# A change to a kernel

A Trainium2 kernel in raw Bass for eight cores. Each change is traced through the code before it is run; then its result is given, and at the end why.

## The inputs

From the reference program:

~~~python
kernel_name = 'mk_seq_preln_d1_jaxref_2048_46e308'
~~~

The reference program's inputs, by name, type and shape, before any split over the cores:

~~~text
L0_attn_x: float32 [4, 4096, 2048]
L0_attn_Wq: float32 [2048, 2048]
L0_attn_Wk: float32 [2048, 2048]
L0_attn_Wv: float32 [2048, 2048]
L0_attn_Wo: float32 [2048, 2048]
L0_attn_norm_w: float32 [2048]
L0_ffn_gate_w: float32 [8, 2048]
L0_ffn_w1: float32 [8, 1024, 2048]
L0_ffn_w2: float32 [8, 2048, 1024]
L0_ffn_w3: float32 [8, 1024, 2048]
L0_ffn_ws1: float32 [1024, 2048]
L0_ffn_ws2: float32 [2048, 1024]
L0_ffn_ws3: float32 [1024, 2048]
~~~

## The kernel

This version passes the check below. Parts that the changes do not touch are left out, as marked.

~~~python
from collections import deque
import numpy as np
import concourse.bass as bass
import concourse.mybir as mybir
from concourse.bass_utils import run_bass_kernel_spmd
from concourse.alu_op_type import AluOpType as OP
F32 = mybir.dt.float32
BF16 = mybir.dt.bfloat16
I32 = mybir.dt.int32
U32 = mybir.dt.uint32
AF = mybir.ActivationFunctionType
AX = mybir.AxisListType
# ... lines 13 to 17 left out
NX = 8
SLOTS = NX * CAP
# ... lines 20 to 26 left out
BLOCKS += [(e, CAP // 128, [(0, 256), (256, CAP - 256)]) for e in range(NX)]
# ... lines 28 to 45 left out
AUSE = [ABUF[:_a].count(ABUF[_a]) for _a in range(24)]
MIXES = ((), (0,), (1, 2), (3,), (4, 5), (6,), (7, 8), (9,))
QH = [(0, 0), (1, 0), (0, 1), (1, 1), (0, 2), (1, 2), (2, 0), (2, 1), (2, 2), (3, 0), (3, 1), (3, 2),
      (4, 0), (4, 1), (0, 3), (4, 2)]
for _h in range(3, H):
    QH += [(1, _h), (2, _h), (3, _h)] + ([(0, _h + 1)] if _h + 1 < H else []) + [(4, _h)]
NG = len(QH)
SLOT = {qh: g for g, qh in enumerate(QH)}
NT = [4 if q else 3 for q, h in QH]
NS = [4 if q in (1, 2, 3) else 3 for q, h in QH]
ON, PH, TC = [], [], []
_at = {}
_on = _tc = 0
for _g, (_q, _h) in enumerate(QH):
    PH.append(_at.get(_h))
    TC.append(_tc)
    _tc += NS[_g]
# ... lines 63 to 69 stand in the diff
for _g in range(15, NG):
# ... lines 71 to 77 stand in the diff
WVUSE = ((1, 3, 5, 7), (0, 2, 4, 6))
# ... lines 79 to 85 stand in the diff
CPY = {}
for _j in range(24):
# ... lines 88 to 94 stand in the diff
COPIES = [("wo", i) for i in range(16)] + sorted(CPY, key=CPY.get)
COPY_AT = {g: [] for g in range(NG)}
for _i, _c in enumerate(COPIES):
    COPY_AT[COPY0 + _i * (SLOT[2, 15] - COPY0) // len(COPIES)].append(_c)
LATE = ((1, 2), (3, 4), (6,))
def t_count(g, n):
    return TC[g] + n + 1
def own(g):
# ... lines 103 to 108 stand in the diff
    units = VAT.get(g, ())
    return units[len(v_first(g)):]
def ln_index(q, i):
    return i if q == 0 else 3 + (q - 1) * 4 + i
def ln_tile(L):
    return (0, L) if L < 3 else (1 + (L - 3) // 4, (L - 3) % 4)
class Kernel:
    def __init__(self):
        nc = self.nc = bass.Bass("TRN2", target_bir_lowering=False)
        din = lambda n, s: nc.dram_tensor(n, s, F32, kind="ExternalInput").ap()
        self.x_own = din("x_own", [TOK, D])
        self.x_pre = din("x_pre", [PRE, D])
        self.wq_t = din("wq_t", [H, 128, D])
# ... lines 122 to 137 left out
        at = lambda n, s, dt, o: nc.alloc_sbuf_tensor_at(n, s, dt, offset=SB0 + o)
# ... lines 139 to 149 left out
        self.wq = [at("wq%d" % i, [128, D], BF16, 179200 + 4096 * i) for i in range(2)] + [self.wq3]
# ... lines 151 to 155 left out
        self.th = at("th", [128, 512], BF16, o)
# ... lines 157 to 160 left out
        self.kT = at("kT", [128, 512], BF16, o + 10368)
# ... lines 162 to 182 left out
        self.lg = at("lg", [128, 8], F32, o + 3872)
        self.mx = at("mx", [128, 8], F32, o + 3904)
        self.ix = at("ix", [128, 8], U32, o + 3936)
        self.ex = at("ex", [128, 8], F32, o + 3968)
        self.rt = at("rt", [128, 16], F32, o + 4000)
        self.m12 = at("m12", [128, 2, 8], F32, o + 4064)
        self.mr = at("mr", [128, 2, 8], F32, o + 4128)
        self.sel = at("sel", [128, 8], BF16, o + 4192)
        self.cnt = at("cnt", [128, 8], F32, o + 4224)
        self.r8 = at("r8", [128, 8], F32, o + 4256)
        self.idx = at("idx", [128, 16, 2], I32, o + 4288)
        self.wts = at("wts", [128, 16, 2], F32, o + 4416)
# ... lines 195 to 201 stand in the diff
        self.g0 = [at("g0_%d" % i, [128, 8, 512], BF16, p) for i, p in enumerate((114688, 122880))]
        self.xg = [at("xg%d" % i, [128, 16, CAP], BF16, 20480 * i) for i in range(2)]
        self.xst = [at("xst%d" % i, [128, D], BF16, 40960 + 4096 * i) for i in range(5)]
        self.gb = at("gb", [128, 8, CAP], BF16, 114688)
        self.eos = [at("eos%d" % i, [128, D], BF16, p) for i, p in enumerate((124928, 131072))]
        self.sil = [at("sil%d" % i, [128, 512], BF16, o + 1024 + 1024 * i) for i in range(2)]
        self.s3x = [at("s3x%d" % i, [128, 4, D], BF16, p) for i, p in enumerate((0, 40960))]
        self.g3 = [at("g3_%d" % i, [128, 8, 512], BF16, p) for i, p in enumerate((20480, 28672))]
        gg = [at("gg%d" % i, [128, D], BF16, p)
              for i, p in enumerate((16384, 36864, 57344, 114688, 118784, 61440))]
        self.gg = [gg[0:2], gg[2:4], gg[4:6]]
        self.acc = [self.y1[0], self.y1[1]]
# ... lines 214 to 223 left out
        self.ps = nc.alloc_psum_tensor("ps", [128, 8, 512], F32)
# ... lines 225 to 255 left out
        self.t_k = sem("t_k")
# ... lines 257 to 265 left out
        self.a_kT = sem("a_kT")
# ... lines 267 to 269 left out
        self.a_sq = sem("a_sq")
        self.v_mask = sem("v_mask")
# ... lines 272 to 277 left out
        self.v_qt = sem("v_qt")
        self.v_T = sem("v_T")
# ... lines 280 to 322 left out
        self.banks = deque([(0, None), (1, None), (2, None)])
        self.bank = {}
# ... lines 325 to 331 left out
    def tiles(self, t, nt):
        return self.part(t, 0, [[128, nt], [64, 2], [1, 64]])
    def pbf(self, b):
        return self.ps[:, b, :].bitcast(BF16)
    def take(self, t, key, freed):
        b, cond = self.banks.popleft()
        if cond:
            t.wait_ge(cond[0], cond[1])
        self.banks.append((b, freed))
        self.bank[key] = b
        return b
    def pe_ln(self, t, L):
        q, i = ln_tile(L)
        t.wait_ge(self.v_xn1, L + 1)
        for hf in range(2):
            b = self.take(t, ("ln", L, hf), (self.a_ln, 2 * L + hf + 1))
            for k in range(8):
                ins = t.transpose(self.pbf(b)[:, k * 128:(k + 1) * 128],
                                  self.xp[L % NSTG][:, (8 * hf + k) * 128:(8 * hf + k + 1) * 128],
                                  self.iden[:, :])
            ins.then_inc(self.t_ln, 1)
    def x_of(self, q):
        return self.xT[q - 1] if q else self.xpT
    def pe_k(self, t, g):
        q, h = QH[g]
        w = 512 if q else PRE
        t.wait_ge(self.d_wk[WBUF[h]], 16 * WUSE[h])
        t.wait_ge(self.a_ln, 2 * (ln_index(q, 3 if q else 2) + 1))
        b = self.take(t, ("k", g), (self.a_th1, g + 1))
        for k in range(16):
# ... lines 362 to 377 stand in the diff
        n = VN[u]
        m = 1 if (q, a) == (0, 1) else 2
        w, c = WVBUF[j], WVUSE[WVBUF[j]].index(j)
        t.wait_ge(self.a_ln, 2 * (ln_index(q, 2 * a + m - 1) + 1))
        b = self.take(t, ("v", n), (self.a_v, n + 1))
        for i in range(m):
            r = (2 * a + i) * 128
            for k in range(16):
                if i == 0 and k % 8 == 0:
                    t.wait_ge(self.d_wv[w][k // 8], 16 * (c + 1))
                ins = t.matmul(self.ps[:, b, i * 256:(i + 1) * 256], self.x_of(q)[:, k, r:r + 128],
                               self.wv[w][:, k * 256:(k + 1) * 256], start=(k == 0), stop=(k == 15))
        ins.then_inc(self.t_v, 1)
# ... lines 391 to 394 left out
    def pe_wo(self, t, n, dg, f0=0, f1=16):
        if f0 == 0:
            t.wait_ge(self.a_sq, own(SLOT[n // 4 + 1, 15]))
            self.take(t, ("wo", n, dg), (self.v_y1, 4 * n + dg + 1))
        b = self.bank["wo", n, dg]
# ... lines 400 to 408 left out
    def pe_x2(self, t, n, take):
        t.wait_ge(self.v_xn2, n + 1)
        for hf in range(2):
            b = take(t, ("x2", n, hf), (self.a_x2, 2 * n + hf + 1))
            for k in range(8):
                ins = t.transpose(self.pbf(b)[:, k * 128:(k + 1) * 128],
# ... lines 415 to 417 left out
    def pe_gate(self, t, n, take):
        t.wait_ge(self.a_x2, 2 * n + 2)
        b = take(t, ("gate", n), (self.v_lg, n + 1))
# ... lines 421 to 424 left out
    def pe_rank(self, t, n, take):
        t.wait_ge(self.v_sel, n + 1)
        b = take(t, ("rank", n), (self.v_cnt, n + 1))
# ... lines 428 to 430 left out
    def pe_left(self, t, step, take):
        if step == 1:
            self.pe_gate(t, 14, take)
        elif step == 2:
            self.pe_x2(t, 15, take)
        elif step == 3:
            self.pe_rank(t, 14, take)
            self.pe_gate(t, 15, take)
        elif step == 6:
            self.pe_rank(t, 15, take)
    def pe_ss(self, t, g):
        q, h = QH[g]
        t.wait_ge(self.a_sq, own(g))
        if own(g) == 64:
            t.wait_ge(self.a_rc, 1)
        for i in range(4):
            c = 4 * (q - 1) + i
            ins = t.matmul(self.ps[:, 7, c:c + 1], self.sq[:, i * 128:(i + 1) * 128], self.ones[:, 0:1],
                           start=(own(g) == 1 and i == 0), stop=(h == 15), skip_group_check=True)
# ... lines 450 to 459 stand in the diff
        t.wait_ge(self.v_qt, own(g))
        if own(g) > 1:
            t.wait_ge(self.v_mask, own(g) - 1)
        for i in range(4):
            c = i * 128
            ins = t.matmul(self.ps[:, 3, c:c + 128], self.kd[:, c:c + 128],
                           self.qt[own(g) % 2][:, c:c + 128], start=True, stop=True)
        ins.then_inc(self.t_sc, 1)
    def pe_u(self, t, g):
        q, h = QH[g]
        t.wait_ge(self.a_kT, g + 1)
        t.wait_ge(self.a_v, VN[h // 2, q, 1] + 1)
        if g:
            t.wait_ge(self.v_T, TC[g])
        for i in range(NS[g]):
            ins = t.matmul(self.ps[:, 5, i * 128:(i + 1) * 128], self.kT[:, i * 128:(i + 1) * 128],
                           self.v_tile(g, i), start=True, stop=True)
        ins.then_inc(self.t_u, 1)
    def pe_o(self, t, g):
        t.wait_ge(self.v_mask, own(g))
        t.wait_ge(self.a_sp, 4 * own(g))
        if own(g) > 1:
            t.wait_ge(self.a_sq, own(g) - 1)
        for i in range(4):
            c = i * 128
            t.matmul(self.ps[:, 6, c:c + 128], self.v_tile(g, i), self.scb[:, c:c + 128],
                     start=True, stop=False)
            ins = t.matmul(self.ps[:, 6, c:c + 128], self.Sp[:, c:c + 128],
                           self.qt[own(g) % 2][:, c:c + 128], start=False, stop=True)
# ... lines 489 to 507 stand in the diff
                self.pe_wo(t, 0, 0, 0, 12)
            if before:
                self.pe_o(t, g - 1)
            for u in v_first(g):
# ... lines 512 to 540 stand in the diff
                if (n, dg) == (0, 3):
                    self.pe_o(t, NG - 1)
                if (n, dg) == (1, 0):
                    self.pe_ss(t, NG - 1)
                if n == 0 and dg == 0:
                    t.wait_ge(self.d_cst, 32)
                if dg == 0 and n >= 2:
                    self.pe_gate(t, n - 2, self.take)
                if dg == 3 and n >= 2:
                    self.pe_rank(t, n - 2, self.take)
                if dg == 3 and n >= 1:
                    self.pe_x2(t, n - 1, self.take)
        self.pe_ffn(t)
        t.wait_ge(self.v_flag, 1)
        r = t.value_load(self.flag[0:1, 0:1])
        with t.If(r > CAP):
            self.pe_general(t)
    def pe_xg(self, t, e):
        for j in range(5):
            n = 5 * e + j
            t.wait_ge(self.d_xst[j], 16 * (e + 1))
            for hf in range(2):
                b = self.take(t, ("xg", n, hf), (self.v_xg if hf else self.a_xg, n + 1))
                for k in range(8):
                    ins = t.transpose(self.pbf(b)[:, k * 128:(k + 1) * 128],
                                      self.xst[j][:, (8 * hf + k) * 128:(8 * hf + k + 1) * 128],
                                      self.iden[:, :])
            ins.then_inc(self.t_xg, 1)
    def pe_ffn(self, t):
        self.banks.appendleft((7, (self.a_rc, 2)))
        for b in range(NB):
# ... lines 572 to 589 stand in the diff
                    self.pe_fifth(t, b, False)
    def pe_hidden(self, t, b, splits):
        if 0 < b < NB - 1:
            t.wait_ge(self.a_xg, 5 * b)
            t.wait_ge(self.v_xg, 5 * b)
        for ic in range(8):
            for wh in range(2):
                c = 24 * b + 2 * ic + wh
                t.wait_ge(self.d_wr[c % NRING], 16 * (c // NRING + 1))
                for s, (off, w) in enumerate(splits):
                    n = HN[b, ic, s]
                    if b == 0 and ic == 0 and wh == 0:
# ... lines 602 to 604 left out
                    bk = self.take(t, (wh, b, ic, s), (self.v_g, n) if wh else (self.a_sil, n))
# ... lines 606 to 608 left out
                    for k in range(16):
                        if b == 0:
                            rhs = self.s0x[s][:, :, k * 128:(k + 1) * 128]
                        elif b < NB - 1:
# ... lines 613 to 618 left out
            if b == 0 and ic < 3:
                for step in LATE[ic]:
                    self.pe_left(t, step, self.take)
# ... lines 622 to 638 left out
    def pe_y(self, t, b, tt, dg):
# ... lines 640 to 642 left out
        elif b < NB - 1:
# ... lines 644 to 647 left out
        bk = self.take(t, ("y", b, tt, dg), freed)
# ... lines 649 to 657 left out
    def pe_fifth(self, t, b, some):
        for dg in range(4):
# ... lines 660 to 663 left out
            bk = self.take(t, ("y", b, 4, dg), (self.v_eo, m) if dg % 2 else (self.a_eo, m))
# ... lines 665 to 667 left out
    def pe_general(self, t):
        ps = self.ps
        t.wait_ge(self.f_go, 1)
        n = 0
        for e in range(NX):
# ... lines 673 to 697 left out
    def act_ln(self, a, L):
        q, i = ln_tile(L)
        for hf in range(2):
            a.wait_ge(self.t_ln, 2 * L + hf + 1)
            b = self.bank["ln", L, hf]
            a.copy(self.x_of(q)[:, 8 * hf:8 * hf + 8, i * 128:(i + 1) * 128],
                   self.pbf(b).rearrange("p (k t) -> p k t", t=128)).then_inc(self.a_ln, 1)
    def act_rs(self, a, tiles):
        for L in tiles:
            a.wait_ge(self.v_ag1, L + 1)
            a.activation(self.mvp[:, L, 2:3], self.mvp[:, L, 1:2], AF.Ln, bias=EPS_LN).then_inc(self.a_tmp, 1)
            self.na_tmp += 1
        a.wait_ge(self.a_tmp, self.na_tmp)
        for L in tiles:
            a.activation(self.mvp[:, L, 3:4], self.mvp[:, L, 2:3], AF.Exp, scale=-0.5).then_inc(self.a_rs1, 1)
# ... lines 713 to 726 left out
    def act_v(self, a, u):
        j, q, p = u
        n = VN[u]
        m = 1 if (q, p) == (0, 1) else 2
        r = (4 * q - 1 if q else 0) + 2 * p
        if j >= 2 and q == 0:
            a.wait_ge(self.t_u, SLOT[0, 2 * j - 3] + 1)
        elif j >= 2:
            a.wait_ge(self.t_o, own(SLOT[q, 2 * j - 3]))
        a.wait_ge(self.t_v, n + 1)
        a.copy(self.v[j % 2][:, r:r + m, :],
               self.ps[:, self.bank["v", n], 0:256 * m].rearrange("p (i e) -> p i e", e=256)
               ).then_inc(self.a_v, 1)
    def act_gates(self, a, g):
        a.wait_ge(self.a_th1, g + 1)
        if g:
            a.wait_ge(self.v_scan, g)
        src = self.tiles(self.th, NT[g])
        a.activation(self.halves(self.AB, 1, 520, NT[g]), src, AF.Tanh, scale=0.25, bias=0.25)
        a.activation(self.halves(self.AB, 261, 520, NT[g]), src, AF.Exp, scale=-0.5,
                     bias=-0.5).then_inc(self.a_w, 1)
    def act_th1(self, a, g):
        w = 128 * NT[g]
        a.wait_ge(self.t_k, g + 1)
# ... lines 751 to 754 left out
        a.activation(self.th[:, 0:w], self.ps[:, self.bank["k", g], 0:w], AF.Tanh,
                     scale=0.5).then_inc(self.a_th1, 1)
    def act_ob(self, a, g):
        q, h = QH[g]
        a.wait_ge(self.t_o, own(g))
        if own(g) > 1:
            a.wait_ge(self.t_ss, own(g) - 1)
        if (q, h) == (1, 4):
            a.wait_ge(self.t_ln, 2 * NX1)
        if (q, h) == (1, 13):
            a.wait_ge(self.d_zero, 16 * (SLOTS // 128))
        if (q, h) == (1, 11):
            a.wait_ge(self.t_k, SLOT[4, 2] + 1)
        if (q, h) == (1, 12):
            a.wait_ge(self.t_q, own(SLOT[4, 2]))
        if (q, h) == (1, 14):
            a.wait_ge(self.t_v, VN[6, 4, 1] + 1)
        a.mul(self.ob[:, h, (q - 1) * 512:q * 512], self.ps[:, 6, :], self.nw[:, h:h + 1])
        a.activation(self.sq[:, :], self.ps[:, 6, :], AF.Square).then_inc(self.a_sq, 1)
    def act_x2(self, a, n):
# ... lines 775 to 777 left out
        for hf in range(2):
            a.wait_ge(self.t_x2, 2 * n + hf + 1)
            a.copy(self.x2_of(n)[:, 1024 * hf:1024 * (hf + 1)],
                   self.pbf(self.bank["x2", n, hf])).then_inc(self.a_x2, 1)
    def act_ex(self, a, n):
        a.wait_ge(self.v_mx, n + 1)
        if n:
            a.wait_ge(self.v_idx, n)
        a.activation(self.ex[:, :], self.mx[:, :], AF.Exp, bias=self.rt[:, 0:1],
                     accum_out=self.rt[:, 1:2]).then_inc(self.a_ex, 1)
    def act_kt(self, a, g):
        w = 128 * NS[g]
# ... lines 790 to 796 stand in the diff
        a.wait_ge(self.v_T, t_count(PH[g], NS[PH[g]] - 1))
        if own(g) > 1:
            a.wait_ge(self.t_o, own(g) - 1)
        for i in range(4):
            if i:
                a.wait_ge(self.v_T, t_count(g, i - 1))
            src = self.Tt[:, i - 1, :] if i else self.T[:, h % 3, :]
            a.mul(self.Sp[:, i * 128:(i + 1) * 128], src, self.Gs[:, g % 2, i:i + 1]).then_inc(self.a_sp, 1)
# ... lines 805 to 834 stand in the diff
            before = g > 0 and QH[g - 1][0] > 0
            tiles = LN_AT.get(g - 1, ())
            if g + 1 < NG:
# ... lines 838 to 869 stand in the diff
                self.act_rs(a, LN_AT[g])
        self.act_rcol(a, 0, 12, 63)
        self.act_ob(a, NG - 1)
        self.act_rcol(a, 12, 16, 64)
        for n in range(1, 16):
            self.act_rs2(a, n - 1)
            if n >= 2:
                self.act_ex(a, n - 2)
            self.act_x2(a, n - 1)
        self.act_rs2(a, 15)
        self.act_ffn(a)
        a.wait_ge(self.v_flag, 1)
        r = a.value_load(self.flag[0:1, 0:1])
        with a.If(r > CAP):
            a.wait_ge(self.f_go, 1)
            for n in range(8 * 4 * NX):
# ... lines 886 to 889 left out
    def act_ffn(self, a):
        for b, (e, nt, splits) in enumerate(BLOCKS):
            for ic in range(8):
                for s, (off, w) in enumerate(splits):
# ... lines 894 to 897 left out
                    a.activation(self.sil[n % 2][:, 0:w], self.ps[:, self.bank[0, b, ic, s], 0:w],
# ... lines 899 to 903 left out
            if b < NX:
                for j in range(5):
                    n = 5 * b + j
                    a.wait_ge(self.t_xg, n + 1)
                    a.copy(self.xg[b % 2][:, 0:8, j * 128:(j + 1) * 128],
                           self.pbf(self.bank["xg", n, 0]).rearrange("p (k t) -> p k t", t=128)
                           ).then_inc(self.a_xg, 1)
            if 0 < b < NB - 1:
                for tt in range(nt):
# ... lines 913 to 915 left out
                    for dg in (0, 2):
                        a.wait_ge(self.t_y, YN[b, tt, dg])
                        a.copy(self.eos[m % 2][:, dg * 512:(dg + 1) * 512],
                               self.ps[:, self.bank["y", b, tt, dg], :]).then_inc(self.a_eo, 1)
    def dve_stats(self, v, L):
        v.wait_ge(self.d_xp[L % NSTG], 16 * (L // NSTG + 1))
        if L:
            v.wait_ge(self.v_ag1, L)
        for j in range(4):
            ins = v.bn_stats(self.st1[:, 6 * j:6 * j + 6], self.xp[L % NSTG][:, 512 * j:512 * (j + 1)])
        ins.then_inc(self.v_tmp, 1)
        self.nv_tmp += 1
        v.wait_ge(self.v_tmp, self.nv_tmp)
        v.bn_aggr(self.mvp[:, L, 0:2], self.st1[:, :]).then_inc(self.v_ag1, 1)
    def dve_norm(self, v, L):
        v.wait_ge(self.a_rs1, L + 1)
        src = self.xp[L % NSTG]
        v.tensor_scalar(src[:, :], src[:, :], self.mvp[:, L, 0:1], self.mvp[:, L, 3:4],
                        OP.subtract, OP.mult).then_inc(self.v_xn1, 1)
# ... lines 935 to 940 left out
    def dve_chain(self, v, g):
        nt = NT[g]
        v.wait_ge(self.v_f2, g + 1)
        if g and own(g - 1):
            v.wait_ge(self.v_qt, own(g - 1))
# ... lines 946 to 953 left out
        v.tensor_tensor(self.tiles(self.kd, nt), self.halves(self.FW, 0, 781, nt),
# ... lines 955 to 968 left out
        ins = v.scalar_tensor_tensor(Gt[:, 1:nt], end[:, 0:nt - 1], BACK, first[:, 1:nt], OP.mult, OP.mult)
# ... lines 970 to 975 left out
    def dve_mask(self, v, g):
# ... lines 977 to 981 left out
        v.tensor_tensor(self.scb[:, :].rearrange("p (i t) -> p i t", t=128),
                        self.ps[:, 3, :].rearrange("p (i t) -> p i t", t=128), mk,
                        OP.mult).then_inc(self.v_mask, 1)
    def dve_state(self, v, g):
# ... lines 986 to 989 left out
        if q:
            v.wait_ge(self.v_T, t_count(PH[g], NS[PH[g]] - 1))
        if g and own(g - 1):
            v.wait_ge(self.a_sp, 4 * own(g - 1))
        for i in range(n):
            if i:
                v.wait_ge(self.v_T, t_count(g, i - 1))
            last = i == n - 1 and q < 4
            if last and q:
                v.wait_ge(self.a_sp, 4 * (own(g) - 1) + 1)
            src = self.Tt[:, i - 1, :] if i else self.T[:, h % 3, :]
            dst = self.T[:, h % 3, :] if last else self.Tt[:, i, :]
            if q or i:
                v.scalar_tensor_tensor(dst, src, self.G[:, g % 2, i:i + 1],
                                       self.ps[:, 5, i * 128:(i + 1) * 128],
                                       OP.mult, OP.add).then_inc(self.v_T, 1)
# ... lines 1006 to 1012 stand in the diff
        v.wait_ge(self.v_qq, own(g))
        v.wait_ge(self.v_scan, g + 1)
        if own(g) > 2:
            v.wait_ge(self.t_o, own(g) - 2)
        v.tensor_tensor(self.tiles(self.qt[own(g) % 2], 4), self.ps[:, b, :].rearrange(
            "p (i s t) -> p i s t", s=2, t=64), self.halves(self.FW, 260, 261, 4),
            OP.mult).then_inc(self.v_qt, 1)
    def dve_norm2(self, v, n):
        v.wait_ge(self.a_rs2, n + 1)
        if n >= 3:
            v.wait_ge(self.d_sc[n % 3], 32 * (n // 3))
            v.wait_ge(self.t_x2, 2 * (n - 2))
        v.tensor_scalar(self.xn2[n % 3][:, :], self.y1[n % 2][:, :], self.mv2[:, 0:1], self.mv2[:, 3:4],
                        OP.subtract, OP.mult).then_inc(self.v_xn2, 1)
    def dve_lg(self, v, n):
# ... lines 1028 to 1030 left out
        v.tensor_copy(self.lg[:, :], self.ps[:, self.bank["gate", n], 0:8]).then_inc(self.v_lg, 1)
# ... lines 1032 to 1052 left out
    def dve_rank(self, v, n):
        b = self.bank["rank", n]
# ... lines 1055 to 1057 left out
        v.tensor_tensor(self.r8[:, :], self.ps[:, b, 0:8], self.cnt[:, :], OP.add).then_inc(self.v_tmp, 1)
        self.nv_tmp += 1
        v.wait_ge(self.v_tmp, self.nv_tmp)
        v.tensor_tensor(self.cnt[:, :], self.ps[:, b, 8:16], self.cnt[:, :], OP.add).then_inc(self.v_cnt, 1)
    def dve_place(self, v, n):
# ... lines 1063 to 1078 left out
        v.wait_ge(self.v_tmp, self.nv_tmp)
        v.tensor_tensor(rt[:, 14:16], rt[:, 10:12], rt[:, 6:8], OP.mult)
        v.scalar_tensor_tensor(self.idx[:, n, :], rt[:, 6:8], FAR, rt[:, 12:14], OP.mult,
                               OP.add).then_inc(self.v_idx, 1)
        v.wait_ge(self.v_idx, n + 1)
        v.tensor_tensor(self.wts[:, n, :], rt[:, 10:12], rt[:, 14:16], OP.subtract)
        v.tensor_scalar(self.mr[:, 0, :], self.m12[:, 0, :], rt[:, 14:15], None,
                        OP.mult).then_inc(self.v_tmp, 1)
        self.nv_tmp += 1
        v.wait_ge(self.v_tmp, self.nv_tmp)
        ins = v.scalar_tensor_tensor(self.cov[:, n, :], self.m12[:, 1, :], rt[:, 15:16], self.mr[:, 0, :],
                                     OP.mult, OP.add)
        if n == 15:
# ... lines 1092 to 1098 stand in the diff
            v.wait_ge(self.v_tmp, self.nv_tmp)
            v.tensor_scalar(self.wide[:, :], self.r8[:, :], float(CAP - 256), None, OP.min)
            v.reduce_max(self.flag[:, 0:1], self.cnt[:, :], axis=AX.X).then_inc(self.v_flag, 1)
    def dve_left(self, v, step):
        if step in (1, 4):
            self.dve_pick(v, 14 + step // 4)
        elif step in (3, 6):
            self.dve_place(v, 13 + step // 3)
    def dve_wo(self, v):
        v.wait_ge(self.a_rc, 1)
        for n in range(16):
            y = self.y1[n % 2]
# ... lines 1111 to 1113 left out
            for dg in range(4):
# ... lines 1115 to 1117 left out
                v.scalar_tensor_tensor(y[:, sl], self.ps[:, self.bank["wo", n, dg], :],
# ... lines 1119 to 1145 left out
        v.tensor_scalar(self.mask[0:64, 0:64], self.xrow[0:64, 0:64], 0.0, BACK, OP.is_ge, OP.mult)
        v.tensor_scalar(self.mask[64:128, 64:128], self.xrow[64:128, 64:128], 0.0, BACK,
                        OP.is_le, OP.mult).then_inc(self.v_cst, 1)
    def dve_clear(self, v):
        v.memset(self.ones[:, :], 1.0)
        v.memset(self.rst[:, :], 0.0)
        v.memset(self.AB[:, :], 0.0).then_inc(self.v_tmp, 1)
        self.nv_tmp += 1
        v.wait_ge(self.v_tmp, self.nv_tmp)
        v.memset(self.part(self.rst, 0, [[65, 16]]), SMALL)
        v.memset(self.cnt[:, :], 0.0).then_inc(self.v_cst, 1)
    def dve_program(self, v):
        self.nv_tmp = 0
# ... lines 1159 to 1181 stand in the diff
            after = g + 1 < NG and QH[g + 1][0] > 0
            if g + 1 < NG:
                self.dve_gates(v, g + 1)
            for L in LN_AT.get(g, ()):
                self.dve_stats(v, L)
            if q:
                self.dve_mask(v, g)
            self.dve_state(v, g)
            if g + 1 < NG:
                self.dve_chain(v, g + 1)
                if after:
                    self.dve_q(v, g + 1)
                self.dve_G(v, g + 1)
            for L in LN_AT.get(g, ()):
                self.dve_norm(v, L)
# ... lines 1197 to 1199 left out
        r = v.value_load(self.flag[0:1, 0:1])
        with v.If(r > CAP):
# ... lines 1202 to 1214 left out
    def dve_ffn(self, v):
        for b, (e, nt, splits) in enumerate(BLOCKS):
            for ic in range(8):
                for s, (off, w) in enumerate(splits):
# ... lines 1219 to 1223 left out
                    v.tensor_tensor(dst, self.sil[n % 2][:, 0:w], self.ps[:, self.bank[1, b, ic, s], 0:w],
# ... lines 1225 to 1235 left out
            if b < NX:
                for j in range(5):
                    n = 5 * b + j
                    v.wait_ge(self.t_xg, n + 1)
                    v.tensor_copy(self.xg[b % 2][:, 8:16, j * 128:(j + 1) * 128],
                                  self.pbf(self.bank["xg", n, 1]).rearrange("p (k t) -> p k t", t=128)
                                  ).then_inc(self.v_xg, 1)
            if b == 0:
                for tt in range(nt):
                    y = self.acc[ABUF[tt]]
                    v.wait_ge(self.d_acc[ABUF[tt]], 16 * (AUSE[tt] + 1))
                    for dg in range(4):
                        sl = slice(dg * 512, (dg + 1) * 512)
                        v.wait_ge(self.t_y, YN[b, tt, dg])
                        v.tensor_tensor(y[:, sl], self.ps[:, self.bank["y", b, tt, dg], :], y[:, sl],
                                        OP.add).then_inc(self.v_z, 1)
            elif b < NB - 1:
                for tt in range(nt):
# ... lines 1254 to 1256 left out
                    for dg in (1, 3):
                        v.wait_ge(self.t_y, YN[b, tt, dg])
                        v.tensor_copy(self.eos[m % 2][:, dg * 512:(dg + 1) * 512],
                                      self.ps[:, self.bank["y", b, tt, dg], :]).then_inc(self.v_eo, 1)
            else:
                for tt in range(nt):
# ... lines 1263 to 1267 left out
                    for dg in range(4):
                        sl = slice(dg * 512, (dg + 1) * 512)
                        v.wait_ge(self.t_y, YN[b, tt, dg])
                        v.tensor_tensor(y[:, sl], self.ps[:, self.bank["y", b, tt, dg], :], y[:, sl],
                                        OP.add).then_inc(self.v_cmb, 1)
    def dve_general(self, v):
        v.wait_ge(self.f_go, 1)
        n = 0
        for e in range(NX):
# ... lines 1277 to 1294 left out
    def pool_wk(self, p, h):
        if h >= 3:
            p.wait_ge(self.t_k, SLOT[4, WPREV[h]] + 1)
        p.dma_start(self.wk[WBUF[h]][:, :], self.wk_t[h, :, :]).then_inc(self.d_wk[WBUF[h]], 16)
    def pool_wq(self, p, h):
        if h >= 3:
            p.wait_ge(self.t_q, own(SLOT[4, WPREV[h]]))
        p.dma_start(self.wq[WBUF[h]][:, :], self.wq_t[h, :, :]).then_inc(self.d_wq[WBUF[h]], 16)
    def pool_wv(self, p, j):
        w = WVBUF[j]
        c = WVUSE[w].index(j)
        if c:
            p.wait_ge(self.t_v, VN[WVUSE[w][c - 1], 4, 1] + 1)
        for hf in range(2):
            p.dma_start(self.wv[w][:, 2048 * hf:2048 * (hf + 1)],
                        self.wv_t[j, :, 2048 * hf:2048 * (hf + 1)]).then_inc(self.d_wv[w][hf], 16)
    def pool_x(self, p, L):
        if L >= NSTG:
            p.wait_ge(self.t_ln, 2 * (L - NSTG) + 2)
        src = self.x_pre[L * 128:(L + 1) * 128, :] if L < 3 else self.x_own[(L - 3) * 128:(L - 2) * 128, :]
        p.dma_start(self.xp[L % NSTG][:, :], src).then_inc(self.d_xp[L % NSTG], 16)
    def pool_copy(self, p, c):
        if c[0] == "wo":
            p.dma_start(self.wob[c[1], :, :], self.wo_t[c[1], :, :]).then_inc(self.d_cp, 16)
        else:
            p.dma_start(self.wcb[CPY[c], :, :], self.w_block(c[0], c[1])).then_inc(self.d_cp, 16)
# ... lines 1321 to 1344 left out
    def pool_chunk(self, p, c):
# ... lines 1346 to 1350 left out
        elif c == 2:
            p.wait_ge(self.t_wo, 64)
        elif c == 14:
# ... lines 1354 to 1356 left out
        elif c == 16:
            p.wait_ge(self.d_x2, 16 * 16)
            p.wait_ge(self.t_gate, 16)
        elif c >= NRING:
            o, i = (c - NRING) // 24, (c - NRING) % 24
            if i < 16:
                p.wait_ge(self.t_u3, HN[o, i // 2, len(BLOCKS[o][2]) - 1])
            else:
                p.wait_ge(self.t_y, YN[o, BLOCKS[o][1] - 1, 3])
        src = self.wcb[CPY[e, j], :, :] if (e, j) in CPY else self.w_block(e, j)
        p.dma_start(self.wr[c % NRING][:, :], src).then_inc(self.d_wr[c % NRING], 16)
    def pool_program(self, p):
        self.limit = p.to_reg(SLOTS - 1)
        p.iota(self.xrow[:, :], [[-1, 128]], channel_multiplier=1,
# ... lines 1371 to 1406 stand in the diff
            self.pool_scatter(p, n)
        for c in range(2, 14):
            self.pool_chunk(p, c)
        self.pool_scatter(p, 14)
        self.pool_scatter(p, 15)
        for c in range(14, 24 * NB):
            if c == 24 * NB - 6:
                for T in range(3):
                    self.pool_gather(p, T)
            if c == 24 * NB - 2:
                self.pool_gather(p, 3)
            self.pool_chunk(p, c)
# ... lines 1419 to 1421 left out
        r = p.value_load(self.flag[0:1, 0:1])
        with p.If(r > CAP):
            p.wait_ge(self.f_go, 1)
            n = 0
            for e in range(NX):
# ... lines 1427 to 1438 left out
    def sp_x(self, s, n):
        if n == 0:
            s.wait_ge(self.t_u, SLOT[4, 13] + 1)
            s.wait_ge(self.t_o, own(SLOT[4, 13]))
        elif n == 1:
# ... lines 1444 to 1448 left out
    def sp_wo(self, s, i):
        s.wait_ge(self.t_k, SLOT[i + 1, 15] + 1)
        s.wait_ge(self.t_q, own(SLOT[i + 1, 15]))
# ... lines 1452 to 1460 left out
    def sp_acc(self, s, a):
# ... lines 1462 to 1465 left out
        elif b < 2:
            s.wait_ge(self.d_y1[b], 16 * 8)
            s.wait_ge(self.v_xn2, 15 + b)
        elif b < 6:
# ... lines 1470 to 1504 left out
    def sp_program(self, s):
        s.wait_ge(self.v_cst, 3)
        for i in range(SLOTS // 128):
            s.wait_ge(self.t_k, 5 + i // 4)
# ... lines 1509 to 1535 left out
        for e in range(NX):
            if 1 <= e < NX - 1:
# ... lines 1538 to 1564 left out
        for i in range(9):
            s.wait_ge(self.d_out[i], 16 * ABUF.count(i))
        s.wait_ge(self.d_out[9], 64)
        s.wait_ge(self.v_flag, 1)
        r = s.value_load(self.flag[0:1, 0:1])
        with s.If(r > CAP):
# ... lines 1571 to 1573 left out
            for e in range(NX):
# ... lines 1575 to 1623 left out
def make_in_maps(inp):
# ... lines 1625 to 1627 left out
    for core in range(8):
        b, half = core // 2, core % 2
        m = dict(w)
        m["x_own"] = _rows(x[b, half * TOK:(half + 1) * TOK, :])
        pre = x[b, TOK - PRE:TOK, :] if half else np.zeros((PRE, D), np.float32)
        m["x_pre"] = _rows(pre)
        maps.append(m)
    return maps
def kernel(**inp):
# ... lines 1637 to 1640 left out
    for core in range(8):
        b, half = core // 2, core % 2
# ... lines 1643 to 1645 left out
        out[b, half * TOK:(half + 1) * TOK, :] = t.reshape(TOK, D)
    return out
~~~

## The check

Each version is built for the chip and then run in the instruction-level simulator with its race detector on. The run must end, and the outputs must be finite and agree with the reference within bounds. A version can fail by a data race, a semaphore race, a deadlock, NaN or inf, wrong values, a read of memory that it has not written, or a refusal by the build. The simulator fills memory that was never written with NaN and refuses most reads of bytes that still belong to an earlier tile.

## Change 1, to the kernel above

~~~diff
--- before.py
+++ after.py
@@ -63,7 +63,7 @@
     _on += 1 if _q else 0
     ON.append(_on)
     _at[_h] = _g
-VAT = {1: [(0, 1, 0), (0, 1, 1)], 2: [(1, 0, 0), (1, 0, 1)], 3: [(1, 1, 0), (1, 1, 1)],
+VAT = {0: [(0, 0, 0), (0, 0, 1)], 1: [(0, 1, 0), (0, 1, 1)], 2: [(1, 0, 0), (1, 0, 1)], 3: [(1, 1, 0), (1, 1, 1)],
        5: [(0, 2, 0), (0, 2, 1)], 6: [(1, 2, 0)], 7: [(1, 2, 1)], 8: [(0, 3, 0), (0, 3, 1)],
        9: [(1, 3, 0)], 10: [(1, 3, 1)], 11: [(0, 4, 0), (0, 4, 1)], 12: [(1, 4, 0)], 13: [(1, 4, 1)]}
 _rest = [(j, b, a) for j in range(2, 8) for b in range(5) for a in range(2)]
@@ -71,7 +71,7 @@
     if QH[_g][0] and _rest:
         _n = 2 if _g + 1 < NG and QH[_g + 1][0] == 0 else 1
         VAT[_g], _rest = _rest[:_n], _rest[_n:]
-VU = [(0, 0, 0), (0, 0, 1)] + [u for g in sorted(VAT) for u in VAT[g]]
+VU = [u for g in sorted(VAT) for u in VAT[g]]
 VN = {u: i for i, u in enumerate(VU)}
 VSLOT = {u: g for g in VAT for u in VAT[g]}
 NV = len(VU)
@@ -79,7 +79,7 @@
 WVBUF = {j: b for b in range(2) for j in WVUSE[b]}
 NX1 = 19
 NSTG = 7
-LN_AT = {0: (7,), 1: (8,), 2: (9,), 3: (10,), 4: (11, 12), 5: (13,), 6: (14,), 7: (15,), 8: (16,), 9: (17, 18)}
+LN_AT = {0: (7,), 1: (8,), 2: (9, 10), 3: (11,), 4: (12, 13), 5: (14,), 6: (15,), 7: (16,), 8: (17,), 9: (18,)}
 WBUF = [h if h < 3 else (h - 3) % 2 for h in range(H)]
 WUSE = [1 if h < 3 else (h - 3) // 2 + 2 for h in range(H)]
 WPREV = [h - 3 if h < 5 else h - 2 for h in range(H)]
@@ -88,7 +88,7 @@
     CPY[8, _j] = len(CPY)
 NSH = len(CPY)
 for _e in range(NX):
-    for _j in range(1, 24, 4):
+    for _j in (1, 3, 6, 9, 11, 14, 17, 19, 22):
         CPY[_e, _j] = len(CPY)
 NCP = len(CPY)
 COPY0 = 14
@@ -103,6 +103,8 @@
     return ON[g]
 def v_first(g):
     units = VAT.get(g, ())
+    if g == 0:
+        return ()
     alone = len(units) == 1 and g + 1 < NG and QH[g + 1][0] == 0
     return () if alone else units[0:1]
 def v_second(g):
@@ -195,7 +197,6 @@
         self.cov = at("cov", [128, 16, 8], F32, o + 4544)
         self.flag = at("flag", [128, 8], I32, o + 5056)
         self.Gs = at("Gs", [128, 2, 4], F32, o + 5216)
-        self.rows = at("rows", [128, 8], I32, o + 5376)
         self.wide = at("wide", [128, 8], I32, o + 5408)
         self.mvp = at("mvp", [128, NX1, 4], F32, o + 5440)
         self.rcol = at("rcol", [128, 32], F32, o + 5248)
@@ -362,16 +363,16 @@
             ins = t.matmul(self.ps[:, b, 0:w], self.wk[WBUF[h]][:, k * 128:(k + 1) * 128],
                            self.x_of(q)[:, k, 0:w], start=(k == 0), stop=(k == 15))
         ins.then_inc(self.t_k, 1)
-    def pe_q(self, t, g, half):
+    def pe_q(self, t, g, k0, k1):
         q, h = QH[g]
-        if half == 0:
+        if k0 == 0:
             t.wait_ge(self.d_wq[WBUF[h]], 16 * WUSE[h])
-            self.take(t, ("q", g), (self.v_qt, own(g)))
-        b = self.bank["q", g]
-        for k in range(8 * half, 8 * half + 8):
-            ins = t.matmul(self.ps[:, b, :], self.wq[WBUF[h]][:, k * 128:(k + 1) * 128],
+            if own(g) > 1:
+                t.wait_ge(self.v_qt, own(g) - 1)
+        for k in range(k0, k1):
+            ins = t.matmul(self.ps[:, 4, :], self.wq[WBUF[h]][:, k * 128:(k + 1) * 128],
                            self.x_of(q)[:, k, :], start=(k == 0), stop=(k == 15))
-        if half:
+        if k1 == 16:
             ins.then_inc(self.t_q, 1)
     def pe_v(self, t, u):
         j, q, a = u
@@ -450,10 +451,9 @@
         ins.then_inc(self.t_ss, 1)
     def pe_kt(self, t, g):
         t.wait_ge(self.v_kd, g + 1)
-        if g:
-            t.wait_ge(self.a_kT, g)
+        b = self.take(t, ("kT", g), (self.a_kT, g + 1))
         for i in range(NS[g]):
-            ins = t.transpose(self.pbf(4)[:, i * 128:(i + 1) * 128],
+            ins = t.transpose(self.pbf(b)[:, i * 128:(i + 1) * 128],
                               self.kd[:, i * 128:(i + 1) * 128], self.iden[:, :])
         ins.then_inc(self.t_kT, 1)
     def pe_sc(self, t, g):
@@ -489,19 +489,15 @@
         ins.then_inc(self.t_o, 1)
     def pe_program(self, t):
         t.wait_ge(self.v_cst, 1)
-        for L in range(3):
+        for L in range(7):
             self.pe_ln(t, L)
         self.pe_k(t, 0)
-        self.pe_v(t, VU[0])
-        self.pe_v(t, VU[1])
-        for L in range(3, 7):
-            self.pe_ln(t, L)
         for g in range(NG):
             q = QH[g][0]
             after = g + 1 < NG and QH[g + 1][0] > 0
             before = g > 0 and QH[g - 1][0] > 0
-            units = VAT.get(g, ())
             tiles = LN_AT.get(g - 1, ())
+            early = after and not v_first(g)
             if g + 1 < NG:
                 self.pe_k(t, g + 1)
             else:
@@ -512,29 +508,38 @@
                 self.pe_v(t, u)
             for L in tiles[0:1]:
                 self.pe_ln(t, L)
+            if early:
+                self.pe_q(t, g + 1, 0, 8)
+            if g == 0:
+                self.pe_q(t, 1, 8, 16)
+                self.pe_v(t, VU[0])
             self.pe_kt(t, g)
-            if after:
-                self.pe_q(t, g + 1, 0)
+            if after and not early:
+                self.pe_q(t, g + 1, 0, 8)
             if g == NG - 1:
                 self.pe_wo(t, 0, 1, 0, 12)
             if q:
                 self.pe_sc(t, g)
-            if not after:
+            if g == 0:
+                self.pe_v(t, VU[1])
+            elif early:
+                self.pe_q(t, g + 1, 8, 12)
+            elif not after:
                 for u in v_second(g):
                     self.pe_v(t, u)
             self.pe_u(t, g)
-            if after:
-                self.pe_q(t, g + 1, 1)
+            if g and after:
+                self.pe_q(t, g + 1, 12 if early else 8, 16)
             if before:
                 self.pe_ss(t, g - 1)
             for L in tiles[1:2]:
                 self.pe_ln(t, L)
-            if after:
+            if g and after:
                 for u in v_second(g):
                     self.pe_v(t, u)
+        self.banks.extendleft([(6, (self.a_sq, 64)), (5, (self.v_T, t_count(NG - 1, 2))),
+                               (4, (self.v_qt, 64)), (3, (self.v_mask, 64))])
         self.pe_wo(t, 0, 2, 0, 12)
-        self.banks.extendleft([(6, (self.a_sq, 64)), (5, (self.v_T, t_count(NG - 1, 2))),
-                               (4, (self.a_kT, NG)), (3, (self.v_mask, 64))])
         for n in range(16):
             for dg in range(4):
                 self.pe_wo(t, n, dg, 12 if n == 0 and dg < 3 else 0)
@@ -572,18 +577,19 @@
             self.pe_hidden(t, b, BLOCKS[b][2])
             if b == 0:
                 t.wait_ge(self.v_flag, 1)
-                count = [t.value_load(self.rows[0:1, e:e + 1]) for e in range(NX)]
+                count = []
                 one = t.to_reg(1)
                 self.cols = [t.shape_register(e) for e in range(NX)]
                 for e in range(NX):
                     width = t.value_load(self.wide[0:1, e:e + 1], min_val=NARROW, max_val=CAP - 256)
+                    count.append(width)
                     t.move_shape([self.cols[e]], [[(one, width), (one, one), (one, one), (one, one)]])
             if b < NX:
                 self.pe_xg(t, b)
             self.pe_down(t, b)
             if 0 < b < NB - 1:
                 banks = deque(self.banks)
-                with t.If(count[b - 1] > 512):
+                with t.If(count[b - 1] > 256):
                     self.pe_fifth(t, b, True)
                 self.banks = banks
                 with t.Else():
@@ -790,7 +796,7 @@
         a.wait_ge(self.t_kT, g + 1)
         if g:
             a.wait_ge(self.t_u, g)
-        a.copy(self.kT[:, 0:w], self.pbf(4)[:, 0:w]).then_inc(self.a_kT, 1)
+        a.copy(self.kT[:, 0:w], self.pbf(self.bank["kT", g])[:, 0:w]).then_inc(self.a_kT, 1)
     def act_sp(self, a, g):
         h = QH[g][1]
         a.wait_ge(self.v_Gs, own(g))
@@ -805,30 +811,20 @@
     def act_thq(self, a, g):
         a.wait_ge(self.t_q, own(g))
         a.wait_ge(self.a_w, g + 1)
-        a.activation(self.th[:, :], self.ps[:, self.bank["q", g], :], AF.Tanh,
+        a.activation(self.th[:, :], self.ps[:, 4, :], AF.Tanh,
                      scale=0.5).then_inc(self.a_thq, 1)
     def act_program(self, a):
         self.na_tmp = 0
         a.wait_ge(self.v_cst, 1)
         self.act_rs(a, (0,))
         self.act_rs(a, (1,))
-        self.act_ln(a, 0)
-        self.act_rs(a, (2,))
-        self.act_ln(a, 1)
-        self.act_ln(a, 2)
+        for L in range(7):
+            self.act_ln(a, L)
+            if L + 2 < 7:
+                self.act_rs(a, (L + 2,))
         self.act_th1(a, 0)
         a.wait_ge(self.v_cst, 2)
         self.act_gates(a, 0)
-        self.act_v(a, VU[0])
-        self.act_v(a, VU[1])
-        self.act_rs(a, (3,))
-        self.act_rs(a, (4,))
-        self.act_ln(a, 3)
-        self.act_rs(a, (5,))
-        self.act_ln(a, 4)
-        self.act_rs(a, (6,))
-        self.act_ln(a, 5)
-        self.act_ln(a, 6)
         for g in range(NG):
             q = QH[g][0]
             after = g + 1 < NG and QH[g + 1][0] > 0
@@ -838,32 +834,28 @@
                 self.act_th1(a, g + 1)
             if g == 2:
                 a.wait_ge(self.d_cst, 32)
-            if v_first(g) or tiles:
-                if g + 1 < NG:
-                    self.act_gates(a, g + 1)
-                if before:
-                    self.act_ob(a, g - 1)
-                for u in v_first(g):
-                    self.act_v(a, u)
-                for L in tiles[0:1]:
-                    self.act_ln(a, L)
-                self.act_kt(a, g)
-            else:
-                self.act_kt(a, g)
-                if g + 1 < NG:
-                    self.act_gates(a, g + 1)
-                if before:
-                    self.act_ob(a, g - 1)
-            if not after:
-                for u in v_second(g):
+            if g + 1 < NG:
+                self.act_gates(a, g + 1)
+            if g == 0:
+                self.act_thq(a, 1)
+                self.act_v(a, VU[0])
+            if before:
+                self.act_ob(a, g - 1)
+            for u in v_first(g):
+                self.act_v(a, u)
+            for L in tiles[0:1]:
+                self.act_ln(a, L)
+            self.act_kt(a, g)
+            if g == 0 or not after:
+                for u in VU[1:2] if g == 0 else v_second(g):
                     self.act_v(a, u)
             if q:
                 self.act_sp(a, g)
-            if after:
+            if g and after:
                 self.act_thq(a, g + 1)
             for L in tiles[1:2]:
                 self.act_ln(a, L)
-            if after:
+            if g and after:
                 for u in v_second(g):
                     self.act_v(a, u)
             if g in LN_AT:
@@ -1006,7 +998,7 @@
             else:
                 v.tensor_copy(dst, self.ps[:, 5, 0:128]).then_inc(self.v_T, 1)
     def dve_q(self, v, g):
-        b = self.bank["q", g]
+        b = 4
         v.wait_ge(self.a_thq, own(g))
         v.scalar_tensor_tensor(self.ps[:, b, :], self.th[:, :], 1.0, self.ps[:, b, :],
                                OP.add, OP.mult).then_inc(self.v_qq, 1)
@@ -1092,7 +1084,6 @@
             ins.then_inc(self.v_tmp, 1)
             self.nv_tmp += 1
             v.wait_ge(self.v_tmp, self.nv_tmp)
-            v.tensor_copy(self.rows[:, :], self.cnt[:, :])
             v.tensor_scalar(self.r8[:, :], self.cnt[:, :], 256.0, float(NARROW), OP.subtract,
                             OP.max).then_inc(self.v_tmp, 1)
             self.nv_tmp += 1
@@ -1159,23 +1150,14 @@
         self.dve_consts(v)
         self.dve_clear(v)
         self.dve_stats(v, 0)
-        self.dve_stats(v, 1)
-        self.dve_norm(v, 0)
-        self.dve_stats(v, 2)
-        self.dve_norm(v, 1)
-        self.dve_norm(v, 2)
+        for L in range(6):
+            self.dve_stats(v, L + 1)
+            self.dve_norm(v, L)
+        self.dve_norm(v, 6)
         v.wait_ge(self.v_cst, 2)
         self.dve_gates(v, 0)
         self.dve_chain(v, 0)
         self.dve_G(v, 0)
-        self.dve_stats(v, 3)
-        self.dve_stats(v, 4)
-        self.dve_norm(v, 3)
-        self.dve_stats(v, 5)
-        self.dve_norm(v, 4)
-        self.dve_stats(v, 6)
-        self.dve_norm(v, 5)
-        self.dve_norm(v, 6)
         v.memset(self.zt[:, :], 0.0).then_inc(self.v_cst, 1)
         for g in range(NG):
             q = QH[g][0]
@@ -1371,36 +1353,37 @@
                allow_small_or_imprecise_dtypes=True).then_inc(self.p_iota, 1)
         p.iota(self.iota8[:, :], [[1, 8]], channel_multiplier=0,
                allow_small_or_imprecise_dtypes=True).then_inc(self.p_iota, 1)
-        for L in range(3):
+        for L in range(7):
             self.pool_x(p, L)
         self.pool_wk(p, 0)
+        self.pool_wq(p, 0)
         self.pool_wv(p, 0)
-        for L in range(3, 7):
-            self.pool_x(p, L)
-        self.pool_wq(p, 0)
+        self.pool_x(p, 7)
         self.pool_wk(p, 1)
+        self.pool_x(p, 8)
+        self.pool_wv(p, 1)
         self.pool_wq(p, 1)
         p.dma_start(self.nw[:, :], self.nw_t[:, :]).then_inc(self.d_cst, 16)
         p.dma_start(self.gw[:, :], self.gw_t[:, :]).then_inc(self.d_cst, 16)
-        self.pool_x(p, 7)
-        self.pool_x(p, 8)
-        self.pool_wv(p, 1)
+        self.pool_x(p, 9)
+        self.pool_x(p, 10)
         self.pool_wk(p, 2)
+        self.pool_x(p, 11)
         self.pool_wq(p, 2)
-        for L in range(9, NX1):
+        for L in range(12, NX1):
             self.pool_x(p, L)
         for g, (q, h) in enumerate(QH):
+            for c in COPY_AT[g]:
+                p.wait_ge(self.t_k, g + 1)
+                self.pool_copy(p, c)
             for nh in range(3, H):
-                if SLOT[4, WPREV[nh]] == g:
+                if SLOT[4, WPREV[nh]] == g + 1:
                     self.pool_wk(p, nh)
                     self.pool_wq(p, nh)
             for j in range(2, 8):
                 w = WVUSE[WVBUF[j]]
                 if VSLOT[w[w.index(j) - 1], 4, 1] == g:
                     self.pool_wv(p, j)
-            for c in COPY_AT[g]:
-                p.wait_ge(self.t_k, g + 1)
-                self.pool_copy(p, c)
         self.pool_chunk(p, 0)
         self.pool_chunk(p, 1)
         for n in range(14):
~~~

### Trace

1. Hunks in order.
- `VAT[0]`, `VU`: the two (0,0,·) units join slot 0; `VU` keeps its order.
- `LN_AT`: LayerNorm tiles 9 to 18 are regrouped.
- `CPY`: nine blocks per expert instead of six (`wcb`, `d_cp`).
- `v_first(0)` returns ().
- `rows` is removed.
- `pe_q`: takes a k range, fixed bank 4, wait on `v_qt`.
- `pe_kt`: bank from the rotation, freed by `a_kT`.
- `pe_program`: seven LN tiles first, new slot-0 order, `early` split of q, earlier `extendleft`.
- `pe_ffn`: `count` becomes `width`, tested against 256.
- `act_kt`, `act_thq`, `dve_q`: matching banks.
- `act_program`, `dve_program`, `pool_program`: reordered.

2. Unit lists. `sorted(VAT)` starts at 0, so `VU[0:2]` is again (0,0,0),(0,0,1) and every `VN` stays. `VSLOT` gains slot 0; Pool looks up only (j,4,1) units. `v_second(0)` would give both units, but PE calls it only in `elif not after` or `if g and after`; at g=0 `after` is true and g is 0, and ACT takes `VU[1:2]` there. Each unit is issued once, by `VU[0]` and `VU[1]`.

3. Does the prologue cycle? DVE runs stats 0, then stats L+1, norm L. ACT runs rs 0, rs 1, then ln L, rs L+2. norm L needs rs L. rs L+2 needs stats L+2, which follows norm L. ln L needs the PE transposes of norm L. For L=4, rs 6 follows ln 4 and stats 6 follows norm 4; norm 6 waits for `a_rs1` 7. Every edge points backwards. Pool issues x 0..6 without a wait; x 7 needs `t_ln` 2. No cycle.

4. Slot 0 by hand, rotation 0,1,2. The LN takes are numbers 0 to 13. k0 is 14 (bank 2), k1 15 (bank 0, `a_ln` 13), v0 16 (bank 1, `a_ln` 14), kT0 17 (bank 2, `a_th1` 1), v1 18 (bank 0, `a_th1` 2). ACT order is th1(1), gates(1), thq(1), v0, kt(0), v1. PE order is k1, q(1) whole, v0, kt(0), v1, u(0). `pe_u` needs `a_v` 2 and `a_kT` 1, both from ACT work whose PE inputs precede u. `act_thq` needs `t_q` 1 and `a_w` 2, the latter from gates(1) just before it. It closes.

5. Slot 1: k2 is take 19 (bank 1, `a_v` 1), v(0,1,0) 20 (bank 2, `a_kT` 1), ln 7 takes 21, 22 (`a_v` 2, `a_th1` 3), kT1 23 (bank 2, `a_v` 3). ACT does th1(2), v, ln 7, kt(1). Generally both engines go k, v_first, ln, kT, then either v_second and ln[1:2], or ln[1:2] and v_second. Each condition looks three takes back, to a consumer already ahead in ACT. Removing the ACT `else` branch puts gates(g+1) and ob(g-1) before kt(g): gates need `v_scan` g+1, from DVE's chain(g) in trip g-1, and ob needs `t_o`, which PE issues before kt.

6. Bank 4. Can a new q overwrite one still being read? `t.wait_ge(self.v_qt, own(g) - 1)` covers DVE's second read; DVE's in-place op follows `a_thq`, so ACT's read is over too. With `after` true, pe_q(g+1) waits for own(g), which dve_q finished in trip g-1 or earlier. No PE instruction after it is needed, even though q's first part precedes pe_sc. Of PE, dve_q itself asks directly only for `t_o` own-2. ACT, DVE and PE are therefore serialised on bank 4.

7. The `early` split. g=4 has no units: k 0..8, kt, 8..12, u, 12..16. `start` comes once at k=0, `stop` and `t_q` at k=15. Between them PE writes a rotating bank from 0..2, bank 5 and, only where q > 0, bank 3, never bank 4, so no `first_mm` clears its bits; the Trainium skill's PSUM page limits the clearing to the written bank. At g=14 the same holds. At g=0 0..8 and 8..16 run back to back and the tail is skipped by `if g and after`.

8. LN deadlines. k for slot 6 (q=2) is in PE trip 5 and needs `a_ln` 22: tile 10 sits in `LN_AT[2]`, transposed in trip 3. Slot 9 needs tile 14 in trip 8; it is transposed in trip 6. Slot 12 needs tile 18 in trip 11; it is transposed in trip 10. Unit (0,4,1) in slot 11 also needs 18: met. Staging: x 10 needs `t_ln` 8; x 14 needs 16 (tile 7, trip 1) and is used by DVE in trip 5; x 18 needs 24 (tile 11, trip 4). Pool is free again well before slot 11.

9. Pool loop. wk(3) now comes at g=11, since SLOT[4,0]=12, and waits for `t_k` 13 and `t_q` own(12), both produced in PE trip 11. The guards inside `pool_wk` and `pool_wq` still name the last reader, so early issue cannot overwrite. wv(2) at g=11 waits for (0,4,1), issued at the end of the same trip. Its first use is slot 15. At the start wk(1) and wq(1) move behind x 7 and x 8, needing only `t_ln` 2 and 4. wk(2) follows x 10, needing `t_ln` 8, before its use in trip 3.

10. Last trip, g=79. Can kT in the rotation starve? Units: 60 from slot 15 on. Slots 15..79 hold 53 with q>0, 12 of them taking two, capacity 65, so the last five (75..79) have none. Takes are wo(0,0), kT79, wo(0,1): three banks, conditions from earlier takes. wo(0,2) would next meet wo(0,0)'s bank, which only v_y1 frees after f 12..16. However `extendleft` now precedes it. The reversed insertion makes 3,4,5,6 the front.

11. wo(0,2) gets bank 3 (`v_mask` 64; pe_sc(79) is issued), wo(0,3) bank 4 (`v_qt` 64), wo(1,0) bank 5 (`v_T` final count; NS is 3, so index 2 is last), wo(1,1) bank 6 (`a_sq` 64). pe_o(79), which writes bank 6, stands at (0,3), before. act_ob(79) needs `t_o` 64 and `t_ss` 63, the latter from pe_ss(78) in trip 79. wo(1,2) then takes wo(0,0)'s bank, whose last four parts were issued at n=0. No cycle.

12. Counts. `wide` is min(max(cnt-256, NARROW), CAP-256). Five 128-row tiles give CAP 640, so the cap is 384 and width > 256 means cnt > 512, provided NARROW is at most 256; its line is left out. A larger NARROW would only take the fifth tile always. `wide` is written by DVE before the reduce that raises `v_flag`, and PE waits for `v_flag` 1. No printed line still reads `rows`.

13. Copies. Eight experts times three more gives 24 extra DMAs. `COPY_AT` scales by `len(COPIES)`, and the last lands at slot 76, waiting for `t_k` 77, reached in PE trip 75. `pool_chunk` looks up `CPY[e, j]`. The `wcb` size and the `d_cp` waits are in left-out lines and are not judged.

14. Nothing printed fails. The riskiest new access is the kT transposes in a rotating bank beside the held wo banks at trip 79. It closes by `self.banks.extendleft(...)` now standing before `self.pe_wo(t, 0, 2, 0, 12)`. The next is bank 4, closed by `t.wait_ge(self.v_qt, own(g) - 1)`. The forecast is a pass, with residual doubt over the left-out `d_cp` waits.

Verdict before the run: it passes the check (chance of passing: 88 in 100).

### Result

The version passed the check. It also gave the right result on a Trainium2 chip.

## Why change 1 passed

A near version deadlocked:

~~~text
DeadlockException: Deadlock detected!
simulate(): machine quiescent with 5 timeline(s) still parked — deadlock:
  Core 0: PE waits for DVE, DVE waits for PE.
  The program has branches, so an instruction said to be still to come may never run.
  Core 0: PE is stuck at I-8373 (EventSemaphore, just before kernel.py:405): v_y1 (Sem222) is 0 and must be >= 1. DVE I-38864 (TensorScalarPtr, kernel.py:1111) would add 1, but comes 1 instruction after I-38863, where DVE is stuck; 63 more instructions would add to it.
[cut]
~~~

From that version to this one:

~~~diff
--- before.py
+++ after.py
@@ -198,5 +198,4 @@
         self.flag = at("flag", [128, 8], I32, o + 5056)
         self.Gs = at("Gs", [128, 2, 4], F32, o + 5216)
-        self.rows = at("rows", [128, 8], I32, o + 5376)
         self.wide = at("wide", [128, 8], I32, o + 5408)
         self.mvp = at("mvp", [128, NX1, 4], F32, o + 5440)
@@ -539,7 +538,7 @@
                 for u in v_second(g):
                     self.pe_v(t, u)
-        self.pe_wo(t, 0, 2, 0, 12)
         self.banks.extendleft([(6, (self.a_sq, 64)), (5, (self.v_T, t_count(NG - 1, 2))),
                                (4, (self.v_qt, 64)), (3, (self.v_mask, 64))])
+        self.pe_wo(t, 0, 2, 0, 12)
         for n in range(16):
             for dg in range(4):
@@ -1086,5 +1085,4 @@
             self.nv_tmp += 1
             v.wait_ge(self.v_tmp, self.nv_tmp)
-            v.tensor_copy(self.rows[:, :], self.cnt[:, :])
             v.tensor_scalar(self.r8[:, :], self.cnt[:, :], 256.0, float(NARROW), OP.subtract,
                             OP.max).then_inc(self.v_tmp, 1)
~~~

The most fragile place is the end of trip 79. `pe_kt` now takes a rotating bank, so banks 0 to 2 go to `pe_wo(t, 0, 0, 0, 12)`, kT79 and `pe_wo(t, 0, 1, 0, 12)`. The next bank in turn is the one held by wo(0,0), freed only by `(self.v_y1, 1)`. DVE's first `v_y1` comes from reading that finished sum, and PE issues f 12 to 16 only later, in the `for n in range(16)` loop.

Here `self.banks.extendleft(...)` stands before `self.pe_wo(t, 0, 2, 0, 12)`. wo(0,2) therefore gets bank 3, freed by `v_mask` 64, whose producers are already issued.

The near version had these two lines swapped. Its message is exactly that wait: PE stuck with `v_y1` 0, needing 1, and DVE I-38864, the instruction that would add it, one place behind the stuck I-38863. That I-38863 waits for the finished wo(0,0) is likely, as DVE's wait lines are left out.

In the kernel before the change, the swapped order was safe: kT lived in fixed bank 4, so the three wo parts filled the three rotating banks. The deciding rule comes from the code: `take` waits for the last holder's release, which must not depend on later PE work.

The trace in hindsight. The forecast was right. Steps 10 and 11 decided it: they count wo(0,0), kT79 and wo(0,1) in three banks, name wo(0,0)'s `v_y1` release as the trap, and give wo(0,2) bank 3. Recounted: 80 slots, 60 units against a capacity of 65, slots 75 to 79 empty, 112 copies with the last at slot 76. Step 12 rested on the left-out `NARROW`, and step 13 left the `wcb` size and `d_cp` waits open. The pass settles these for the tested inputs; the chip run gave the right result too.

To carry over. When a short-lived buffer moves from a fixed PSUM bank into a rotation that also holds unfinished sums, recount the takes at the last trip and check that no take waits for a release that needs later work of the same engine.
